# A change to a kernel

A Trainium2 kernel in raw Bass. Each change is traced through the code before it is run; then its result is given, and at the end why.

## The kernel

This version passes the check below. Parts that the changes do not touch are left out, as marked.

~~~python
from contextlib import ExitStack
import concourse.bass as bass
from concourse import mybir
ALU = mybir.AluOpType
ACT = mybir.ActivationFunctionType
F32 = mybir.dt.float32
F16 = mybir.dt.float16
U32 = mybir.dt.uint32
I32 = mybir.dt.int32
AX_X = mybir.AxisListType.X
P = 128
G = 4
Q, K, V, O = range(4)
EPS = 1e-5
X_UP = 4096.0
W_UP = 16384.0
# ... lines 17 to 31 stand in the diff
    _, S, _ = ctx_in.shape
    E = sim_matrix.shape[1]
    assert T == P and C == P and E == 16 and B % G == 0
    NG = B // G
    N = G * P
    X_LOADS = [0, G, 2 * G, B // 4, B // 2, 3 * B // 4, B]
    RSQRT_C = float(P) ** -0.5
    PAIRS = E // 2
    with ExitStack() as ctx:
        def sb(name, shape, dt=F32):
            return ctx.enter_context(nc.sbuf_tensor(name, shape, dt))
        def psum(name):
            return ctx.enter_context(nc.psum_tensor(name, [P, N], F32))
        def sem(name):
            return ctx.enter_context(nc.semaphore(name))
        x_all = sb("x_all", [P, B, C])
        ctx_g = sb("ctx_g", [S, G, C])
        w_hi = sb("w_hi", [P, 4, E, P], F16)
        w_lo = sb("w_lo", [P, 4, E, P], F16)
        stage = sb("stage", [P, 4, E, P])
# ... lines 52 to 61 stand in the diff
        iota_f = sb("iota_f", [P, E])
        minus_half = sb("minus_half", [P, G])
# ... lines 64 to 86 left out
        score_scale = sb("score_scale", [P, 1])
        out_scale = sb("out_scale", [P, 1])
# ... lines 89 to 109 left out
        x2T = sb("x2T", [P, N])
# ... lines 111 to 116 left out
        gate_e = sb("gate_e", [P, G, E])
        fb0 = sb("fb0", [P, G, E])
# ... lines 119 to 125 stand in the diff
        kT = sb("kT", [P, N])
        vT = sb("vT", [P, N])
        v_sb = sb("v_sb", [P, G, P])
        nmax_c = sb("nmax_c", [P, G])
        pc = sb("pc", [P, G, P])
        sum_c = sb("sum_c", [P, G])
# ... lines 132 to 139 stand in the diff
        m1 = psum("m1")
        x_in = [sem(f"x_in{c}") for c in range(len(X_LOADS) - 1)]
# ... lines 142 to 157 left out
        lo_done = sem("lo_done")
# ... lines 159 to 163 left out
        xnT_sb = sem("xnT_sb")
# ... lines 165 to 173 left out
        vx_sb = sem("vx_sb")
# ... lines 175 to 177 left out
        x1_done = sem("x1_done")
# ... lines 179 to 192 left out
        w_ready = sem("w_ready")
        wT_ps = sem("wT_ps")
# ... lines 195 to 213 stand in the diff
        cmax_done = sem("cmax_done")
        cexp_done = sem("cexp_done")
        rsum_c_done = sem("rsum_c_done")
        rs_d_done = sem("rs_d_done")
# ... lines 218 to 255 stand in the diff
            else:
                wait(eng, used, (E - 1) * g + e + 1)
        def before(g, e, slots):
            return (g, e - slots) if e >= slots else (g - 1, E + e - slots)
        def rows(t, g, b):
            return t[:, bass.ds(G * g + b, 1), :].rearrange("p a c -> p (a c)")
        def tok(b):
            return slice(b * P, (b + 1) * P)
        HIGH_AT = [(-1, 2), (-1, 4), (-1, 8), (0, 1)]
        LOW_AT = [(-1, 7), (-1, 9), (-1, 10), (0, 3)]
        @block.sync
        def _(sp):
# ... lines 268 to 270 left out
            def load_x(c):
                seqs = slice(X_LOADS[c], X_LOADS[c + 1])
                sp.dma_start(x_all[:, seqs, :], x_v[:, seqs, :]).then_inc(x_in[c], 16)
            load_x(0)
            sp.dma_start(ctx_g[:], c_v[:, 0:G, :]).then_inc(ctx_loaded, 16)
            sp.dma_start(wq_sb[:], Wq).then_inc(kq_in, 16)
            sp.dma_start(wk_sb[:], Wk).then_inc(kq_in, 16)
            for m, w in enumerate((q_proj, k_proj, v_proj, o_proj)):
                sp.dma_start(stage[:, m], w.rearrange("e c h -> c e h")).then_inc(proj_in[m], 16)
# ... lines 280 to 283 left out
            def load_context(g):
                sp.wait_ge(ctxT_ps, g)
                sp.dma_start(ctx_g[:], c_v[:, bass.ds(G * g, G), :]).then_inc(ctx_loaded, 16)
            def weight_rows(g):
                wait(sp, wT_sb, g + 1)
                sp.dma_start(w_rows[bass.ds(g, 1)].rearrange("a r n -> (a r) n"), wT[:]).then_inc(w_rows_in, 16)
                wait(sp, w_rows_in, 16 * g + 16)
            def spread(g, j, ring, done, full_done):
                wait(sp, full_done, E * g + 2 * (j - W_SLOTS + 1))
                src = w_rows[bass.ds(g, 1), 2 * G * j:2 * G * (j + 1), :].rearrange("a r n -> (a r n)")
                sp.dma_start(ring[:, j % W_SLOTS].rearrange("p e n -> p (e n)"),
                             src.partition_broadcast(P)).then_inc(done[j % W_SLOTS], 16)
# ... lines 296 to 314 stand in the diff
                        load_context(g1 + 1)
                    if s == 9 and has(g2):
                        weight_rows(g2)
                        for j in range(3):
# ... lines 319 to 325 stand in the diff
                    if s == 15:
                        spread_q(g2, 5)
            passes(sp, body)
            sp.wait_ge(out_stored, 16 * NG)
        @block.gpsimd
        def _(pool):
            nc.gpsimd.memset(ident[:], 0.0).then_inc(pool_set, 1)
            nc.gpsimd.memset(ones[:], 1.0)
            nc.gpsimd.memset(w_new[:], 0.0)
# ... lines 335 to 343 left out
            def first_rstd(g):
# ... lines 345 to 351 left out
                nc.gpsimd.tensor_tensor(shift1[:], shift1[:], rstd1[:], ALU.mult).then_inc(rstd1_step, 1)
            def second_rstd(g):
# ... lines 354 to 356 left out
                nc.gpsimd.tensor_scalar(rstd2[:], mv2[:, :, 1], EPS, None, ALU.add).then_inc(rstd2_step, 1)
# ... lines 358 to 360 left out
                nc.gpsimd.tensor_tensor(shift2[:], shift2[:], rstd2[:], ALU.mult).then_inc(rstd2_step, 1)
            def second_norm(g):
                wait(pool, rnorm_done, g)
                nc.gpsimd.tensor_scalar(norm2[:], mv2[:, :, 1], float(C), None, ALU.mult).then_inc(norm_step, 1)
# ... lines 365 to 367 left out
                nc.gpsimd.tensor_tensor(norm2[:], norm2[:], rstd2[:], ALU.mult).then_inc(norm_step, 1)
            def zq_low(g, e):
# ... lines 370 to 397 stand in the diff
            act.dma_start(gx[:], g_xattn.partition_broadcast(P)).then_inc(small_in, 16)
            act.dma_start(gf[:], g_ffn.partition_broadcast(P)).then_inc(small_in, 16)
# ... lines 400 to 407 left out
            nc.scalar.activation(exp_0[:], tanh_f[:], ACT.Exp)
            act.wait_ge(prep_pe, 2)
            nc.scalar.activation(m_kq[:], acc[Q][:, 0:P], ACT.Copy).then_inc(m_kq_done, 1)
            nc.scalar.activation(wvT[:], acc[K][:, 0:P], ACT.Copy, scale=tanh_x[:]).then_inc(wvT_done, 1)
            def weight_high(m):
                act.wait_ge(prep_dve, 5)
                nc.scalar.activation(w_hi[:, m], stage[:, m], ACT.Copy, scale=w_up[:, m:m + 1]).then_inc(hi_done, 1)
            def zq_high(g, e):
                wait(act, zq_full_done, E * g + e + 1)
# ... lines 417 to 429 stand in the diff
                    if s == E - 1 and has(i):
                        wait(act, cscore_ps, i)
                        wait(act, v_tok_ps, i)
                        for m, dst in enumerate((qT, kT, vT)):
                            wait(act, acc_ps[m], i + 1)
                            nc.scalar.activation(dst[:], acc[m][:], ACT.Copy,
# ... lines 436 to 443 stand in the diff
                        nc.scalar.activation(v_sb[:].rearrange("p b h -> p (b h)"), m0[:],
                                             ACT.Copy).then_inc(v_tok_sb, 1)
                    if s == 1 and has(g2):
                        wait(act, rstd2_step, 3 * g2 + 3)
                        wait(act, x2T_ps, g2)
                        for b in range(G):
# ... lines 450 to 469 stand in the diff
                        for b in range(G):
                            last = nc.scalar.activation(xn[:, b, :], rows(x_all, g1, b), ACT.Identity,
                                                        bias=shift1[:, b:b + 1], scale=rstd1[:, b:b + 1])
                        last.then_inc(xn_done, 1)
                    if s == 4 and has(gc):
                        wait(act, cpT_ps, gc + 1)
                        wait(act, oT_ps, gc)
                        nc.scalar.activation(pcT[:], m1[:], ACT.Copy).then_inc(cpT_sb, 1)
                    if s == 5 and has(g1):
                        wait(act, xnT_ps, g1 + 1)
                        wait(act, xscore_ps, g1)
                        nc.scalar.activation(xnT[:], m0[:], ACT.Copy).then_inc(xnT_sb, 1)
                    if s == 5 and has(g2):
                        wait(act, gate_arg_done, g2 + 1)
                        nc.scalar.activation(gate_e[:], gate_arg[:], ACT.Exp).then_inc(gate_exp, 1)
                    if s == 6 and has(g1):
                        wait(act, ctxT_ps, g1 + 1)
                        wait(act, vx_ps, g1)
                        nc.scalar.activation(ctxT[:], m1[:, 0:G * S], ACT.Copy).then_inc(ctxT_sb, 1)
                    if s == 7 and has(g1):
# ... lines 490 to 503 stand in the diff
                        wait(act, rsum_x_done, g1)
                        for b in range(G):
                            last = nc.scalar.activation(px[:, b, :], m1[:, b * S:(b + 1) * S], ACT.Exp,
                                                        bias=nmax_x[:, b:b + 1],
                                                        accum_out=sum_x[:, b:b + 1])
                        last.then_inc(xexp_done, 1)
                    if s == 10 and has(g1):
                        wait(act, vx_ps, g1 + 1)
                        wait(act, att_ps, g1)
                        nc.scalar.activation(vx[:], m0[0:S, :], ACT.Copy).then_inc(vx_sb, 1)
                    if s == 11 and has(g2):
                        wait(act, x2T_sb, g2 + 1)
                        wait(act, zq_full_done, E * g2)
                        nc.scalar.activation(x2T_p[:], x2T[:], ACT.Copy).then_inc(x2T_moved, 1)
                    if s == 12 and has(g1):
# ... lines 519 to 526 stand in the diff
            def stats(g, src, bn, mv, done):
                for b in range(G):
                    last = nc.vector.bn_stats(bn[:, b, :], rows(src, g, b))
                last.then_inc(done, 1)
                wait(dve, done, 2 * g + 1)
                for b in range(G):
                    last = nc.vector.bn_aggr(mv[:, b, :], bn[:, b, :])
                last.then_inc(done, 1)
            def setup():
                dve.wait_ge(small_in, 16 * 5)
                nc.vector.tensor_tensor(sim_sq[:], sim_sb[:], sim_sb[:], ALU.mult).then_inc(prep_dve, 1)
# ... lines 538 to 540 left out
                nc.vector.tensor_copy(sim_sq[:], acc[V][:, 0:E]).then_inc(prep_dve, 1)
# ... lines 542 to 594 left out
            def gate_mask(g):
# ... lines 596 to 601 left out
                nc.vector.scalar_tensor_tensor(out=gate_arg[:], in0=logit[:], scalar=0.0,
                                               in1=gate_max[:].unsqueeze(2).broadcast_to([P, G, E]),
                                               op0=ALU.max, op1=ALU.subtract).then_inc(gate_arg_done, 1)
# ... lines 605 to 609 left out
                link(nc.vector.tensor_tensor(fb1[:], iota_b, top_at[:, :, 1:2].broadcast_to([P, G, E]),
                                             ALU.is_equal), 5)
                link(nc.vector.tensor_tensor(fb0[:], fb0[:], fb1[:], ALU.add), 6)
                link(nc.vector.tensor_tensor(fb0[:], fb0[:], inactive[:].unsqueeze(2).broadcast_to([P, G, E]),
                                             ALU.mult), 7)
                link(nc.vector.scalar_tensor_tensor(out=mask[:], in0=logit[:], scalar=0.0, in1=fb0[:],
                                                    op0=ALU.is_gt, op1=ALU.add), EXP_AT)
            def gate_softmax(g):
                def link(ins, n):
                    ins.then_inc(gate_step, 1)
                    dve.wait_ge(gate_step, GATE_STEPS * g + n)
                wait(dve, gate_exp, g + 1)
# ... lines 622 to 629 stand in the diff
                if e == 0:
                    wait(dve, x2T_moved, g + 1)
                if e % 2 == 0:
                    j = e // 2
                    wait(dve, wq_in[j % W_SLOTS], 16 * (PAIRS // W_SLOTS * g + j // W_SLOTS + 1))
# ... lines 635 to 665 stand in the diff
                    weight_max(Q)
# ... lines 667 to 674 stand in the diff
                        nc.vector.tensor_reduce(nmax_c[:], m1[:].rearrange("p (b t) -> p b t", b=G), AX_X,
                                                ALU.max, negate=True).then_inc(cmax_done, 1)
                        wait(dve, cmax_done, 2 * gc + 1)
                        nc.vector.tensor_scalar(nmax_c[:], nmax_c[:], score_scale[:], None,
                                                ALU.mult).then_inc(cmax_done, 1)
                    if s == 3 and has(gc):
                        wait(dve, cexp_done, gc + 1)
                        nc.vector.reciprocal(rsum_c[:], sum_c[:]).then_inc(rsum_c_done, 1)
                    if s == 3 and has(g2):
                        wait(dve, norm_step, 3 * g2 + 3)
                        nc.vector.tensor_scalar(rnorm2[:], norm2[:], 1e-12, X_UP, ALU.max,
                                                ALU.mult).then_inc(rnorm_done, 1)
# ... lines 687 to 694 left out
                    if s == 9 and has(g1):
                        wait(dve, xscore_ps, g1 + 1)
                        wait(dve, xexp_done, g1)
                        nc.vector.tensor_reduce(nmax_x[:], m1[:, 0:G * S].rearrange("p (b t) -> p b t", b=G),
                                                AX_X, ALU.max, negate=True).then_inc(xmax_done, 1)
                    if s == 9 and first:
                        weight_max(K)
                    if s == 10 and has(g1 + 1):
                        first_stats(g1 + 1)
                    if s == 11 and has(g1):
                        wait(dve, xexp_done, g1 + 1)
# ... lines 706 to 724 stand in the diff
                        for b in range(G):
                            last = nc.vector.scalar_tensor_tensor(
                                out=rows(x_all, g1, b), in0=m1[:, tok(b)], scalar=rsum_x[:, b:b + 1],
                                in1=rows(x_all, g1, b), op0=ALU.mult, op1=ALU.add)
                        last.then_inc(x1_done, 1)
                    if s == 15 and has(g1):
                        wait(dve, x1_done, g1 + 1)
                        wait(dve, rstd2_step, 3 * g1)
                        wait(dve, norm_step, 3 * g1)
                        stats(g1, x_all, bn2, mv2, bn2_done)
# ... lines 735 to 747 stand in the diff
        def _(pe):
            pe.wait_ge(kq_in, 16 * 2)
            nc.tensor.matmul(acc[Q][:, 0:P], wk_sb[:], wq_sb[:], start=True, stop=True).then_inc(prep_pe, 1)
            pe.wait_ge(consts, 1)
            pe.wait_ge(small_in, 16 * 5)
            nc.tensor.transpose(acc[K][:, 0:P], wv_sb[:], ident[:]).then_inc(prep_pe, 1)
            pe.wait_ge(prep_dve, 1)
            nc.tensor.matmul(acc[V][:, 0:E], ones[:], sim_sq[:], start=True, stop=True).then_inc(prep_pe, 1)
            def share_weight_max():
                pe.wait_ge(wmax_done, 4)
                pe.wait_ge(prep_dve, 3)
                nc.tensor.transpose(acc[V][0:4, 0:P], wmax[:], ident[:]).then_inc(wmax_ps, 1)
                pe.wait_ge(prep_chain, 4)
# ... lines 761 to 767 stand in the diff
                wait_zq_low(pe, i, s)
                for m in (Q, K, V):
                    if s == 0:
                        wait(pe, acc_sb[m], i)
                    for n, (w, half) in enumerate(((w_hi, 0), (w_lo, 0), (w_hi, 1))):
                        last = nc.tensor.matmul(acc[m][:], w[:, m, s, :], zq[:, half, s % Z_SLOTS, :],
                                                start=(s == 0 and n == 0), stop=(s == E - 1 and n == 2))
                        if (m, n) in SMALL_AT:
                            small_product(i, s, SMALL_AT.index((m, n)))
                    if s == E - 1:
# ... lines 778 to 799 stand in the diff
                                            start=True, stop=True)
                    if b == G - 1:
                        last.then_inc(logit_ps, 1)
                if s == 9 and has(g1):
                    if b == 0:
                        wait(pe, xnT_sb, g1 + 1)
                        wait(pe, kxT_sb, g1 + 1)
                    last = nc.tensor.matmul(m1[:, b * S:(b + 1) * S], xnT[:, tok(b)],
# ... lines 808 to 816 stand in the diff
                        experts(i, s)
# ... lines 818 to 840 stand in the diff
                        for b in range(G):
                            last = nc.tensor.transpose(m0[:, tok(b)], x2[:, b, :], ident[:])
                        last.then_inc(x2T_ps, 1)
                    if s == 4 and has(gc):
                        wait(pe, cexp_done, gc + 1)
                        for b in range(G):
                            last = nc.tensor.transpose(m1[:, tok(b)], pc[:, b, :], ident[:])
                        last.then_inc(cpT_ps, 1)
                    if s == 5 and has(g1):
                        wait(pe, xn_done, g1 + 1)
                        wait(pe, logit_read, cap(i + 2))
                        for b in range(G):
                            last = nc.tensor.transpose(m0[:, tok(b)], xn[:, b, :], ident[:])
                        last.then_inc(xnT_ps, 1)
# ... lines 855 to 900 stand in the diff
                            last = nc.tensor.transpose(m1[0:S, tok(b)], px[:, b, :], ident[:])
                        last.then_inc(pxT_ps, 1)
                    if s == 14 and has(g1):
                        wait(pe, pxT_sb, g1 + 1)
                        wait(pe, vx_sb, g1 + 1)
                        for b in range(G):
# ... lines 907 to 912 stand in the diff
def kernel(**inputs):
    import numpy as _np
# ... lines 915 to 927 left out
~~~

## The check

Each version is built for the chip and then run in the instruction-level simulator with its race detector on. The run must end, and the outputs must be finite and agree with the reference within bounds. A version can fail by a data race, a semaphore race, a deadlock, NaN or inf, wrong values, a read of memory that it has not written, or a refusal by the build. The simulator fills memory that was never written with NaN and refuses most reads of bytes that still belong to an earlier tile.

## Change 1, to the kernel above

~~~diff
--- before.py
+++ after.py
@@ -17,15 +17,14 @@
 W_SLOTS = 4
 F_SLOTS = 4
 Z_SLOTS = 8
+G_SLOTS = 3
 LEAD = 4
 O_READY = 7
-O_EARLY = {8: (0,), 9: (1,), 10: (2,), 11: (3,), 12: (4,), 13: (5,), 14: (6,), 15: (7,)}
-O_LATE = {0: (8,), 1: (9,), 2: (10, 11), 3: (12, 13), 4: (14,), 5: (15,)}
-O_FIRST = 11
+Y_FIRST = 8
 GATE_STEPS = 12
 EXP_AT = 8
-Q_LOW_DVE = (0, 4, 11, 12)
-O_LOW_DVE = (1, 6, 9)
+QUAD = 4
+PAIRS_Y = 8
 def flamingo_gated_moe_attention(nc, x, ctx_in, g_xattn, g_ffn, Wk, Wq, Wv, sim_matrix, gates,
                                  q_proj, k_proj, v_proj, o_proj, out):
     B, T, C = x.shape
@@ -52,10 +51,6 @@
         zq = sb("zq", [P, 2, Z_SLOTS, N], F16)
         zq_full = sb("zq_full", [P, F_SLOTS, N])
         wq_bc = sb("wq_bc", [P, W_SLOTS, 2, N])
-        zo = stage[:, 0:2].rearrange("p m e c -> p (m e c)").bitcast(F16).rearrange(
-            "p (h k n) -> p h k n", h=2, k=Z_SLOTS)
-        wo_bc = stage[:, 2:4].rearrange("p m e c -> p (m e c)").rearrange("p (k e n) -> p k e n", k=W_SLOTS, e=2)
-        zo_full = sb("zo_full", [P, F_SLOTS, N])
         ident = sb("ident", [P, P])
         ones = sb("ones", [P, P])
         iota_i = sb("iota_i", [P, E], I32)
@@ -119,7 +114,8 @@
         fb1 = sb("fb1", [P, G, E])
         mask = sb("mask", [P, G, E])
         wsum = sb("wsum", [P, G])
-        w_new = sb("w_new", [P, 2, E, G])
+        w_new = sb("w_new", [P, G_SLOTS, 2, E, G])
+        w_out = sb("w_out", [P, 2, E, G])
         wT = sb("wT", [E * G, P])
         w_rows = nc.dram_tensor("w_rows", [NG, E * G, P], F32, kind="Internal").ap()
         qT = sb("qT", [P, N])
@@ -132,8 +128,10 @@
         rsum_c = sb("rsum_c", [P, G])
         rs_d = sb("rs_d", [P, G])
         pcT = sb("pcT", [P, N])
-        outT = sb("outT", [P, N])
-        acc = [psum("acc_q"), psum("acc_k"), psum("acc_v"), psum("acc_o")]
+        oT = sb("oT", [P, 2, 2, N], F16)
+        y_end = sb("y_end", [P, 4, QUAD, P])
+        acc = [psum("acc_q"), psum("acc_k"), psum("acc_v")]
+        y0 = psum("y0")
         x2T_p = psum("x2T_p")
         oT_p = psum("oT_p")
         m0 = psum("m0")
@@ -195,19 +193,12 @@
         wT_sb = sem("wT_sb")
         w_rows_in = sem("w_rows_in")
         wq_in = [sem(f"wq_in{k}") for k in range(W_SLOTS)]
-        wo_in = [sem(f"wo_in{k}") for k in range(W_SLOTS)]
         zq_full_done = sem("zq_full_done")
         zq_hi_done = sem("zq_hi_done")
         zq_lo_pool = sem("zq_lo_pool")
-        zq_lo_dve = sem("zq_lo_dve")
         zq_used = sem("zq_used")
-        zo_full_done = sem("zo_full_done")
-        zo_hi_done = sem("zo_hi_done")
-        zo_lo_pool = sem("zo_lo_pool")
-        zo_lo_dve = sem("zo_lo_dve")
-        zo_used = sem("zo_used")
-        acc_ps = [sem("q_ps"), sem("k_ps"), sem("v_ps"), sem("out_ps")]
-        acc_sb = [sem("q_sb"), sem("k_sb"), sem("vT_sb"), sem("outT_sb")]
+        acc_ps = [sem("q_ps"), sem("k_ps"), sem("v_ps")]
+        acc_sb = [sem("q_sb"), sem("k_sb"), sem("vT_sb")]
         v_tok_ps = sem("v_tok_ps")
         v_tok_sb = sem("v_tok_sb")
         cscore_ps = sem("cscore_ps")
@@ -218,38 +209,42 @@
         cpT_ps = sem("cpT_ps")
         cpT_sb = sem("cpT_sb")
         oT_ps = sem("oT_ps")
-        out_tok_ps = sem("out_tok_ps")
-        out_done = sem("out_done")
+        oT_hi_done = sem("oT_hi_done")
+        oT_lo_done = sem("oT_lo_done")
+        w_out_done = sem("w_out_done")
+        y_ps = sem("y_ps")
+        y_added = sem("y_added")
+        y_end_ps = sem("y_end_ps")
+        y_end_scaled = sem("y_end_scaled")
+        y_end_added = sem("y_end_added")
         block = ctx.enter_context(nc.Block())
         def wait(eng, s, count):
-            if not isinstance(count, int) or count > 0:
+            if count > 0:
                 eng.wait_ge(s, count)
         def cap(groups):
-            return min(groups, NG) if isinstance(groups, int) else groups
+            return min(groups, NG)
         def has(g):
-            return not isinstance(g, int) or 0 <= g < NG
+            return 0 <= g < NG
         def passes(eng, body):
             for i in range(-2, NG + 2):
                 body(i)
         def zq_at(i, s):
             g, e = (i, s + LEAD) if s < E - LEAD else (i + 1, s - E + LEAD)
             return [(g, e)] if has(g) else []
-        def zo_at(i, s):
-            late = [(i - 2, e) for e in O_LATE.get(s, ())] if has(i - 2) else []
-            return late + ([(i - 1, e) for e in O_EARLY.get(s, ())] if has(i - 1) else [])
-        def out_at(i, s):
-            g, e = (i - 1, s - O_FIRST) if s >= O_FIRST else (i - 2, s + E - O_FIRST)
-            return [(g, e)] if has(g) else []
-        def wait_low(eng, g, e, on_dve, pool_sem, dve_sem):
-            if e in on_dve:
-                wait(eng, dve_sem, len(on_dve) * g + on_dve.index(e) + 1)
-            else:
-                n = E - len(on_dve)
-                wait(eng, pool_sem, n * g + e - sum(d < e for d in on_dve) + 1)
+        Y_BANKS = (y0, oT_p)
+        END_Y_BANKS = ((acc[Q], acc[K]), (acc[V], x2T_p))
+        END_BANKS = ((y0, oT_p, m0, m1), (acc[Q], acc[K], acc[V], x2T_p))
+        def end_fill(g, p):
+            return g == NG - 2 and p >= PAIRS_Y // 2
+        def y_at(i, s):
+            if s % 2 == 1 or i >= NG:
+                return []
+            g, p = (i - 1, (s - Y_FIRST) // 2) if s >= Y_FIRST else (i - 2, (s + E - Y_FIRST) // 2)
+            return [(g, p)] if has(g) else []
+        def y_banks(g, p):
+            return END_Y_BANKS[p % 2] if end_fill(g, p) else Y_BANKS
         def wait_zq_low(eng, g, e):
-            wait_low(eng, g, e, Q_LOW_DVE, zq_lo_pool, zq_lo_dve)
-        def wait_zo_low(eng, g, e):
-            wait_low(eng, g, e, O_LOW_DVE, zo_lo_pool, zo_lo_dve)
+            wait(eng, zq_lo_pool, E * g + e + 1)
         def wait_used(eng, g, e, used, last):
             if e == E - 1:
                 wait(eng, last, g + 1)
@@ -296,19 +291,16 @@
             def spread_q(g, j):
                 if has(g):
                     spread(g, j, wq_bc, wq_in, zq_full_done)
-            def spread_o(g, j):
-                if has(g):
-                    if isinstance(g, int) and g == 0 and j == 0:
-                        sp.wait_ge(lo_done, 4)
-                    spread(g, j, wo_bc, wo_in, zo_full_done)
             def store(g):
-                wait(sp, out_done, g + 1)
+                if g < NG - 1:
+                    wait(sp, y_added, 8 * PAIRS_Y * (g + 1))
+                else:
+                    wait(sp, y_added, 8 * PAIRS_Y * g + 4 * PAIRS_Y)
+                    wait(sp, y_end_added, 4 * PAIRS_Y)
                 sp.dma_start(o_v[:, bass.ds(G * g, G), :], x_all[:, bass.ds(G * g, G), :]).then_inc(out_stored, 16)
             def body(i):
                 g1, g2, gc, gd = i + 2, i + 1, i - 1, i - 2
                 for s in range(E):
-                    if s % 2 == 1:
-                        spread_o(gc, s // 2)
                     if s in (2, 4):
                         spread_q(i, PAIRS - 2 + s // 4)
                     if s == 7 and has(g1 + 1):
@@ -319,7 +311,7 @@
                             spread_q(g2, j)
                     if s == 12:
                         spread_q(g2, 3)
-                    if s == 13 and has(gd):
+                    if s == 8 and has(gd):
                         store(gd)
                     if s == 14:
                         spread_q(g2, 4)
@@ -370,28 +362,31 @@
                 wait(pool, zq_hi_done, E * g + e + 1)
                 nc.gpsimd.tensor_tensor(zq[:, 1, e % Z_SLOTS, :], zq_full[:, e % F_SLOTS, :],
                                         zq[:, 0, e % Z_SLOTS, :], ALU.subtract).then_inc(zq_lo_pool, 1)
-            def zo_low(g, e):
-                wait(pool, zo_hi_done, E * g + e + 1)
-                nc.gpsimd.tensor_tensor(zo[:, 1, e % Z_SLOTS, :], zo_full[:, e % F_SLOTS, :],
-                                        zo[:, 0, e % Z_SLOTS, :], ALU.subtract).then_inc(zo_lo_pool, 1)
+            def y_end_add(k):
+                g = NG - 1
+                for j in range(QUAD):
+                    for b in range(2):
+                        n = 2 * (QUAD * k + j) + b
+                        wait(pool, y_end_scaled, 2 * k + b + 1)
+                        wait(pool, y_end_added, n - 1)
+                        nc.gpsimd.tensor_tensor(rows(x_all, g, 2 + b), y_end[:, 2 * (k % 2) + b, j, :],
+                                                rows(x_all, g, 2 + b), ALU.add).then_inc(y_end_added, 1)
             def body(i):
                 g1, g2 = i + 2, i + 1
-                if isinstance(i, int) and i == -2:
+                if i == -2:
                     first_rstd(0)
                     setup_norms()
                 for s in range(E):
                     if s == 0 and has(g2):
                         second_rstd(g2)
                     for g, e in zq_at(i, s):
-                        if e not in Q_LOW_DVE:
-                            zq_low(g, e)
-                    for g, e in zo_at(i, s):
-                        if e not in O_LOW_DVE:
-                            zo_low(g, e)
+                        zq_low(g, e)
                     if s == 1 and has(g2):
                         second_norm(g2)
                     if s == 11 and has(g1 + 1):
                         first_rstd(g1 + 1)
+                    if i == NG and s >= E - QUAD:
+                        y_end_add(s - E + QUAD)
             passes(pool, body)
         @block.scalar
         def _(act):
@@ -417,13 +412,18 @@
                 wait_used(act, *before(g, e, Z_SLOTS), zq_used, acc_ps[V])
                 nc.scalar.activation(zq[:, 0, e % Z_SLOTS, :], zq_full[:, e % F_SLOTS, :],
                                      ACT.Copy).then_inc(zq_hi_done, 1)
-            def zo_high(g, e):
-                if isinstance(g, int) and g == 0 and e == 0:
-                    act.wait_ge(lo_done, 4)
-                wait(act, zo_full_done, E * g + e + 1)
-                wait_used(act, *before(g, e, Z_SLOTS), zo_used, acc_ps[O])
-                nc.scalar.activation(zo[:, 0, e % Z_SLOTS, :], zo_full[:, e % F_SLOTS, :],
-                                     ACT.Copy).then_inc(zo_hi_done, 1)
+            def y_end_scale(k):
+                g = NG - 1
+                wait(act, w_out_done, 2 * g + 2)
+                for b in range(2):
+                    wait(act, y_end_ps, QUAD * k + 2 + b + 1)
+                    wait(act, y_end_added, 2 * QUAD * (k - 2) + 2 * QUAD)
+                    for j in range(QUAD):
+                        e = QUAD * k + j
+                        last = nc.scalar.activation(y_end[:, 2 * (k % 2) + b, j, :],
+                                                    END_BANKS[k % 2][2 + b][:, tok(j)], ACT.Copy,
+                                                    scale=w_out[:, g % 2, e, 2 + b:3 + b])
+                    last.then_inc(y_end_scaled, 1)
             def body(i):
                 g1, g2, gc, gd = i + 2, i + 1, i - 1, i - 2
                 for s in range(E):
@@ -436,8 +436,6 @@
                                                  scale=1.0 / (X_UP * W_UP)).then_inc(acc_sb[m], 1)
                     for g, e in zq_at(i, s):
                         zq_high(g, e)
-                    for g, e in zo_at(i, s):
-                        zo_high(g, e)
                     if s == 0 and has(gc):
                         wait(act, v_tok_ps, gc + 1)
                         wait(act, oT_ps, gc)
@@ -450,20 +448,20 @@
                             last = nc.scalar.activation(x2[:, b, :], rows(x_all, g2, b), ACT.Identity,
                                                         bias=shift2[:, b:b + 1], scale=rstd2[:, b:b + 1])
                         last.then_inc(x2_done, 1)
-                    if s == 2 and has(gc):
-                        wait(act, cmax_done, 2 * gc + 2)
-                        wait(act, cpT_ps, gc)
-                        wait(act, rsum_c_done, gc)
-                        for b in range(G):
-                            last = nc.scalar.activation(pc[:, b, :], m1[:, tok(b)], ACT.Exp,
-                                                        bias=nmax_c[:, b:b + 1], scale=score_scale[:],
-                                                        accum_out=sum_c[:, b:b + 1])
-                        last.then_inc(cexp_done, 1)
                     if s == 2 and has(g2):
                         wait(act, x2T_ps, g2 + 1)
                         wait(act, x2T_moved, g2)
                         wait(act, logit_ps, g2)
                         nc.scalar.activation(x2T[:], m0[:], ACT.Copy, scale=X_UP).then_inc(x2T_sb, 1)
+                    if s == 2 and has(gc):
+                        wait(act, cmax_done, 2 * gc + 2)
+                        wait(act, cpT_ps, gc)
+                        wait(act, rsum_c_done, gc)
+                        for b in range(G):
+                            last = nc.scalar.activation(pc[:, b, :], m1[:, tok(b)], ACT.Exp,
+                                                        bias=nmax_c[:, b:b + 1], scale=score_scale[:],
+                                                        accum_out=sum_c[:, b:b + 1])
+                        last.then_inc(cexp_done, 1)
                     if s == 3 and has(g1):
                         wait(act, rstd1_step, 3 * g1 + 3)
                         wait(act, xnT_ps, g1)
@@ -490,14 +488,14 @@
                         wait(act, kxT_ps, g1 + 1)
                         wait(act, xscore_ps, g1)
                         nc.scalar.activation(kxT[:], m1[:, 0:G * S], ACT.Copy, scale=RSQRT_C).then_inc(kxT_sb, 1)
+                    if s == Y_FIRST and has(gc):
+                        wait(act, oT_ps, gc + 1)
+                        wait(act, y_ps, PAIRS_Y * (gc - 1))
+                        nc.scalar.activation(oT[:, gc % 2, 0, :], oT_p[:], ACT.Copy).then_inc(oT_hi_done, 1)
                     if s == 8 and has(g2):
                         wait(act, wT_ps, g2 + 1)
                         wait(act, w_rows_in, 16 * g2)
                         nc.scalar.activation(wT[:], m0[0:E * G, 0:P], ACT.Copy).then_inc(wT_sb, 1)
-                    if s == 10 and has(gd):
-                        wait(act, acc_ps[O], gd + 1)
-                        wait(act, out_tok_ps, gd)
-                        nc.scalar.activation(outT[:], acc[O][:], ACT.Copy).then_inc(acc_sb[O], 1)
                     if s == 10 and has(g1):
                         wait(act, xmax_done, g1 + 1)
                         wait(act, pxT_ps, g1)
@@ -519,8 +517,10 @@
                         wait(act, pxT_ps, g1 + 1)
                         wait(act, att_ps, g1)
                         nc.scalar.activation(pxT[:], m1[0:S, :], ACT.Copy).then_inc(pxT_sb, 1)
-                    if isinstance(i, int) and (i, s) in HIGH_AT:
+                    if (i, s) in HIGH_AT:
                         weight_high(HIGH_AT.index((i, s)))
+                    if i == NG and s >= E - QUAD:
+                        y_end_scale(s - E + QUAD)
             passes(act, body)
         @block.vector
         def _(dve):
@@ -622,8 +622,8 @@
                 link(nc.vector.tensor_tensor(mask[:], gate_e[:], mask[:], ALU.mult), EXP_AT + 1)
                 link(nc.vector.reduce_sum(wsum[:], mask[:], AX_X), EXP_AT + 2)
                 link(nc.vector.reciprocal(wsum[:], wsum[:]), EXP_AT + 3)
-                wait(dve, wT_ps, g)
-                nc.vector.tensor_tensor(w_new[:, 0].rearrange("p e b -> p b e"), mask[:],
+                wait(dve, w_out_done, 2 * (g - G_SLOTS) + 2)
+                nc.vector.tensor_tensor(w_new[:, g % G_SLOTS, 0].rearrange("p e b -> p b e"), mask[:],
                                         wsum[:].unsqueeze(2).broadcast_to([P, G, E]), ALU.mult).then_inc(w_ready, 1)
                 dve.sem_inc(gate_step, 1)
             def zq_scale(g, e):
@@ -635,31 +635,43 @@
                 wait_zq_low(dve, *before(g, e, F_SLOTS))
                 nc.vector.tensor_tensor(zq_full[:, e % F_SLOTS, :], wq_bc[:, e // 2 % W_SLOTS, e % 2], x2T_p[:],
                                         ALU.mult).then_inc(zq_full_done, 1)
-            def zo_scale(g, e):
-                if e == 0:
-                    wait(dve, oT_ps, g + 1)
-                if e % 2 == 0:
-                    j = e // 2
-                    wait(dve, wo_in[j % W_SLOTS], 16 * (PAIRS // W_SLOTS * g + j // W_SLOTS + 1))
-                wait_zo_low(dve, *before(g, e, F_SLOTS))
-                nc.vector.tensor_tensor(zo_full[:, e % F_SLOTS, :], wo_bc[:, e // 2 % W_SLOTS, e % 2], oT_p[:],
-                                        ALU.mult).then_inc(zo_full_done, 1)
-            def zq_low(g, e):
-                wait(dve, zq_hi_done, E * g + e + 1)
-                nc.vector.tensor_tensor(zq[:, 1, e % Z_SLOTS, :], zq_full[:, e % F_SLOTS, :],
-                                        zq[:, 0, e % Z_SLOTS, :], ALU.subtract).then_inc(zq_lo_dve, 1)
-            def zo_low(g, e):
-                wait(dve, zo_hi_done, E * g + e + 1)
-                nc.vector.tensor_tensor(zo[:, 1, e % Z_SLOTS, :], zo_full[:, e % F_SLOTS, :],
-                                        zo[:, 0, e % Z_SLOTS, :], ALU.subtract).then_inc(zo_lo_dve, 1)
+            def out_weights(g):
+                wait(dve, rsum_c_done, g + 1)
+                nc.vector.tensor_scalar(rs_d[:], rsum_c[:], out_scale[:], None, ALU.mult).then_inc(w_out_done, 1)
+                wait(dve, w_out_done, 2 * g + 1)
+                wait(dve, y_added, 8 * PAIRS_Y * (g - 1))
+                nc.vector.tensor_tensor(w_out[:, g % 2], w_new[:, g % G_SLOTS, 0],
+                                        rs_d[:].unsqueeze(1).broadcast_to([P, E, G]), ALU.mult).then_inc(w_out_done, 1)
+            def oT_low(g):
+                wait(dve, oT_hi_done, g + 1)
+                nc.vector.tensor_tensor(oT[:, g % 2, 1, :], oT_p[:], oT[:, g % 2, 0, :],
+                                        ALU.subtract).then_inc(oT_lo_done, 1)
+            def y_add(g, k, seqs, banks, first):
+                for j in range(QUAD):
+                    for b, bank in zip(seqs, banks):
+                        e = QUAD * k + j
+                        wait(dve, y_added, first - 1)
+                        nc.vector.scalar_tensor_tensor(
+                            out=rows(x_all, g, b), in0=bank[:, tok(j)], scalar=w_out[:, g % 2, e, b:b + 1],
+                            in1=rows(x_all, g, b), op0=ALU.mult, op1=ALU.add).then_inc(y_added, 1)
+                        first += 1
+            def y_pair_add(g, p):
+                wait(dve, w_out_done, 2 * g + 2)
+                wait(dve, y_ps, PAIRS_Y * g + p + 1)
+                seqs = (0, 1) if p % 2 == 0 else (2, 3)
+                y_add(g, p // 2, seqs, y_banks(g, p), 8 * (PAIRS_Y * g + p))
+            def y_end_add(k):
+                g = NG - 1
+                wait(dve, w_out_done, 2 * g + 2)
+                wait(dve, y_end_ps, QUAD * k + 2)
+                y_add(g, k, (0, 1), END_BANKS[k % 2], 8 * (PAIRS_Y * g + k))
             def first_stats(g):
-                if isinstance(g, int):
-                    dve.wait_ge(x_in[max(c for c, first in enumerate(X_LOADS) if first <= g * G)], 16)
+                dve.wait_ge(x_in[max(c for c, first in enumerate(X_LOADS) if first <= g * G)], 16)
                 wait(dve, rstd1_step, 3 * g)
                 stats(g, x_all, bn1, mv1, bn1_done)
             def body(i):
                 g1, g2, gc, gd = i + 2, i + 1, i - 1, i - 2
-                first, second = isinstance(i, int) and i == -2, isinstance(i, int) and i == -1
+                first, second = i == -2, i == -1
                 if first:
                     first_stats(0)
                     setup()
@@ -667,8 +679,6 @@
                 for s in range(E):
                     for g, e in zq_at(i, s):
                         zq_scale(g, e)
-                    for g, e in zo_at(i, s):
-                        zo_scale(g, e)
                     if s == 1 and has(gc):
                         wait(dve, cscore_ps, gc + 1)
                         wait(dve, cexp_done, gc)
@@ -706,19 +716,18 @@
                         nc.vector.reciprocal(rsum_x[:], sum_x[:]).then_inc(rsum_x_done, 1)
                     if s == 11 and first:
                         weight_max(V)
-                    if s == 12 and has(gd):
-                        wait(dve, out_tok_ps, gd + 1)
-                        wait(dve, rs_d_done, gd + 1)
-                        for b in range(G):
-                            last = nc.vector.scalar_tensor_tensor(
-                                out=rows(x_all, gd, b), in0=m0[:, tok(b)], scalar=rs_d[:, b:b + 1],
-                                in1=rows(x_all, gd, b), op0=ALU.mult, op1=ALU.add)
-                        last.then_inc(out_done, 1)
-                    if s == 12 and has(gc):
-                        wait(dve, rsum_c_done, gc + 1)
-                        wait(dve, out_done, gc)
-                        nc.vector.tensor_scalar(rs_d[:], rsum_c[:], out_scale[:], None,
-                                                ALU.mult).then_inc(rs_d_done, 1)
+                    if s == O_READY and has(gc) and i < NG:
+                        out_weights(gc)
+                    if s == Y_FIRST and has(gc):
+                        oT_low(gc)
+                    for g, p in y_at(i, s - 1):
+                        y_pair_add(g, p)
+                    if i == NG and s in (1, 2, 8, 9):
+                        y_pair_add(gd, PAIRS_Y // 2 + (1, 2, 8, 9).index(s))
+                    if i == NG and s == 10:
+                        out_weights(gc)
+                    if i == NG and s >= E - QUAD:
+                        y_end_add(s - E + QUAD)
                     if s == 14 and has(g1):
                         wait(dve, att_ps, g1 + 1)
                         wait(dve, rsum_x_done, g1 + 1)
@@ -735,13 +744,7 @@
                     if s == 15 and first:
                         weight_max(O)
                         setup_weights()
-                    for g, e in zq_at(i, s):
-                        if e in Q_LOW_DVE:
-                            zq_low(g, e)
-                    for g, e in zo_at(i, s):
-                        if e in O_LOW_DVE:
-                            zo_low(g, e)
-                    if isinstance(i, int) and (i, s) in LOW_AT:
+                    if (i, s) in LOW_AT:
                         weight_low(LOW_AT.index((i, s)))
             passes(dve, body)
         @block.tensor
@@ -761,7 +764,7 @@
                 pe.wait_ge(wvT_done, 1)
                 nc.tensor.matmul(acc[K][:, 0:4], ones[0:4, :], wmax_d[:], start=True, stop=True).then_inc(wmax_ps, 1)
             def experts(i, s):
-                if isinstance(i, int) and i == 0 and s == 0:
+                if i == 0 and s == 0:
                     pe.wait_ge(lo_done, 3)
                     pe.wait_ge(wmax_ps, 2)
                     pe.wait_ge(prep_chain, 5)
@@ -778,22 +781,49 @@
                         last.then_inc(acc_ps[m], 1)
                 if s < E - 1:
                     last.then_inc(zq_used, 1)
-            def out_expert(g, e):
-                if isinstance(g, int) and g == 0 and e == 0:
-                    pe.wait_ge(lo_done, 4)
-                wait_zo_low(pe, g, e)
-                if e == 0:
-                    wait(pe, acc_sb[O], g)
-                for n, (w, half) in enumerate(((w_hi, 0), (w_lo, 0), (w_hi, 1))):
-                    last = nc.tensor.matmul(acc[O][:], w[:, O, e, :], zo[:, half, e % Z_SLOTS, :],
-                                            start=(e == 0 and n == 0), stop=(e == E - 1 and n == 2))
-                last.then_inc(acc_ps[O] if e == E - 1 else zo_used, 1)
+            def y_chunk(g, k, b, bank):
+                for n, (half, w) in enumerate(((0, w_hi), (0, w_lo), (1, w_hi))):
+                    last = nc.tensor.matmul(bank[:], oT[:, g % 2, half, tok(b)],
+                                            w[:, O, QUAD * k:QUAD * (k + 1), :].rearrange("p e c -> p (e c)"),
+                                            start=(n == 0), stop=(n == 2))
+                return last
+            def y_pair(g, p):
+                if p == 0:
+                    if g == 0:
+                        pe.wait_ge(lo_done, 4)
+                    pe.wait_ge(oT_hi_done, g + 1)
+                    pe.wait_ge(oT_lo_done, g + 1)
+                done = 8 * (PAIRS_Y * g + p)
+                if not end_fill(g, p):
+                    wait(pe, y_added, done)
+                elif p < PAIRS_Y // 2 + 2:
+                    for m in ((Q, K), (V,))[p % 2]:
+                        wait(pe, acc_sb[m], NG)
+                    wait(pe, zq_full_done, E * NG)
+                else:
+                    wait(pe, y_added, done - 8)
+                for b, bank in zip((0, 1) if p % 2 == 0 else (2, 3), y_banks(g, p)):
+                    last = y_chunk(g, p // 2, b, bank)
+                last.then_inc(y_ps, 1)
+            def y_end(k):
+                g = NG - 1
+                if k == 0:
+                    wait(pe, oT_hi_done, NG)
+                    wait(pe, oT_lo_done, NG)
+                    wait(pe, y_added, 8 * (PAIRS_Y * g - PAIRS_Y // 2))
+                elif k == 1:
+                    wait(pe, y_added, 8 * PAIRS_Y * g)
+                else:
+                    wait(pe, y_added, 8 * (PAIRS_Y * g + k - 1))
+                    wait(pe, y_end_scaled, 2 * (k - 1))
+                for b in range(G):
+                    y_chunk(g, k, b, END_BANKS[k % 2][b]).then_inc(y_end_ps, 1)
             SMALL_AT = [(Q, 1), (K, 0), (K, 2), (V, 1)]
             def small_product(i, s, b):
                 g1, g2 = i + 2, i + 1
                 if s == 4 and has(g2):
                     if b == 0:
-                        if isinstance(i, int) and i == -1:
+                        if i == -1:
                             pe.wait_ge(prep_dve, 4)
                         wait(pe, x2T_sb, g2 + 1)
                     last = nc.tensor.matmul(m0[:, b * E:(b + 1) * E], x2T[:, tok(b)], sn[:],
@@ -808,9 +838,15 @@
                                             kxT[:, b * S:(b + 1) * S], start=True, stop=True)
                     if b == G - 1:
                         last.then_inc(xscore_ps, 1)
+            def scores(g, i):
+                wait(pe, acc_sb[K], g + 1)
+                wait(pe, x1_done, cap(i + 2))
+                for b in range(G):
+                    done = nc.tensor.matmul(m1[:, tok(b)], qT[:, tok(b)], kT[:, tok(b)], start=True, stop=True)
+                done.then_inc(cscore_ps, 1)
             def body(i):
                 g1, g2, gc, gd = i + 2, i + 1, i - 1, i - 2
-                if isinstance(i, int) and i == -1:
+                if i == -1:
                     share_weight_max()
                 for s in range(E):
                     if has(i):
@@ -818,23 +854,19 @@
                     else:
                         for b in range(G):
                             small_product(i, s, b)
-                    for g, e in out_at(i, s):
-                        out_expert(g, e)
+                    end = i == NG
+                    if s == 0 and end:
+                        scores(gc, i)
                     if s == 0 and has(gc):
                         wait(pe, acc_sb[V], gc + 1)
-                        wait(pe, out_done, i - 2)
-                        if isinstance(i, int):
-                            wait(pe, vx_sb, cap(i + 2))
-                        for b in range(G):
-                            last = nc.tensor.transpose(m0[:, tok(b)], vT[:, tok(b)], ident[:])
-                        last.then_inc(v_tok_ps, 1)
-                    if s == 1 and has(gc):
-                        wait(pe, acc_sb[K], gc + 1)
-                        wait(pe, x1_done, cap(i + 2))
-                        for b in range(G):
-                            last = nc.tensor.matmul(m1[:, tok(b)], qT[:, tok(b)], kT[:, tok(b)],
-                                                    start=True, stop=True)
-                        last.then_inc(cscore_ps, 1)
+                        wait(pe, vx_sb, cap(i + 2))
+                        for b in range(G):
+                            done = nc.tensor.transpose(m0[:, tok(b)], vT[:, tok(b)], ident[:])
+                        done.then_inc(v_tok_ps, 1)
+                    if end and s < 2:
+                        y_pair(gd, PAIRS_Y // 2 + s)
+                    if s == 1 and has(gc) and not end:
+                        scores(gc, i)
                     if s == 2 and has(g2):
                         wait(pe, x2_done, g2 + 1)
                         wait(pe, v_tok_sb, cap(i))
@@ -855,46 +887,42 @@
                     if s == O_READY and has(gc):
                         wait(pe, v_tok_sb, gc + 1)
                         wait(pe, cpT_sb, gc + 1)
-                        wait(pe, zo_full_done, E * gc)
+                        wait(pe, y_added, 8 * (PAIRS_Y * gc - (PAIRS_Y // 2 if end else 0)))
                         for b in range(G):
                             last = nc.tensor.matmul(oT_p[:, tok(b)], v_sb[:, b, :], pcT[:, tok(b)],
                                                     start=True, stop=True)
                         last.then_inc(oT_ps, 1)
+                    if end and s in (8, 9):
+                        y_pair(gd, PAIRS_Y - 10 + s)
+                    if end and s >= E - QUAD:
+                        y_end(s - E + QUAD)
                     if s == 6 and has(g1):
                         wait(pe, ctx_loaded, 16 * g1 + 16)
                         wait(pe, cpT_sb, cap(i))
-                        if isinstance(i, int):
-                            wait(pe, x1_done, cap(i + 2))
+                        wait(pe, x1_done, cap(i + 2))
                         for b in range(G):
                             last = nc.tensor.transpose(m1[:, b * S:(b + 1) * S], ctx_g[:, b, :],
                                                        ident[0:S, 0:S])
                         last.then_inc(ctxT_ps, 1)
                     if s == 7 and has(g1):
-                        if isinstance(i, int) and i == -2:
+                        if i == -2:
                             pe.wait_ge(m_kq_done, 1)
                         wait(pe, ctxT_sb, g1 + 1)
                         nc.tensor.matmul(m1[:, 0:G * S], m_kq[:], ctxT[:], start=True, stop=True).then_inc(kxT_ps, 1)
                     if s == 8 and has(g2):
                         wait(pe, w_ready, g2 + 1)
                         wait(pe, xnT_sb, cap(i + 3))
-                        nc.tensor.transpose(m0[:, 0:P], w_new[:].rearrange("p h e b -> p (h e b)"),
+                        nc.tensor.transpose(m0[:, 0:P], w_new[:, g2 % G_SLOTS].rearrange("p h e b -> p (h e b)"),
                                             ident[:]).then_inc(wT_ps, 1)
                     if s == 10 and has(g1):
-                        if isinstance(i, int) and i == -2:
+                        if i == -2:
                             pe.wait_ge(wvT_done, 1)
                         wait(pe, wT_sb, cap(i + 2))
-                        if isinstance(i, int):
-                            wait(pe, xnT_sb, g1 + 1)
+                        wait(pe, xnT_sb, g1 + 1)
                         for b in range(G):
                             last = nc.tensor.matmul(m0[0:S, tok(b)], ctxT[:, b * S:(b + 1) * S], wvT[:],
                                                     start=True, stop=True)
                         last.then_inc(vx_ps, 1)
-                    if s == 12 and has(gd):
-                        wait(pe, acc_sb[O], gd + 1)
-                        wait(pe, vx_sb, cap(i + 3))
-                        for b in range(G):
-                            last = nc.tensor.transpose(m0[:, tok(b)], outT[:, tok(b)], ident[:])
-                        last.then_inc(out_tok_ps, 1)
                     if s == 12 and has(g1):
                         wait(pe, xexp_done, g1 + 1)
                         for b in range(G):
@@ -907,6 +935,8 @@
                             last = nc.tensor.matmul(m1[:, tok(b)], pxT[:, tok(b)], vx[:, tok(b)],
                                                     start=True, stop=True)
                         last.then_inc(att_ps, 1)
+                    for g, p in y_at(i, s):
+                        y_pair(g, p)
             passes(pe, body)
 _INS = ['x', 'ctx_1024', 'g_xattn', 'g_ffn', 'L0_xattn_Wk', 'L0_xattn_Wq', 'L0_xattn_Wv', 'L0_ffn_sim_matrix',
         'L0_ffn_gates', 'L0_ffn_q_proj', 'L0_ffn_k_proj', 'L0_ffn_v_proj', 'L0_ffn_o_proj']
~~~

### Trace

1. Hunks, in order.
- Constants: `G_SLOTS=3`, `Y_FIRST=8`, `QUAD=4`, `PAIRS_Y=8`; the O_* and *_LOW_DVE lists go.
- Buffers: `zo`, `wo_bc`, `zo_full`, `outT` go; `w_new` gets 3 slots; `w_out`, `oT` (f16), `y_end` are new; bank `acc_o` becomes `y0`.
- Semaphores: the zo and out ones go; `oT_hi_done`, `oT_lo_done`, `w_out_done`, `y_ps`, `y_added` and the three `y_end_*` come.
- Helpers: `y_at`, `end_fill`, `y_banks`; zq low counts are on `zq_lo_pool` only.
- SP: no `spread_o`; the store is at s=8 on `y_added`.
- Pool: all zq lows, plus `y_end_add`.
- ACT: `y_end_scale`, the high half of oT, a reorder at s=2, no outT.
- DVE: `out_weights`, `oT_low`, `y_add`, end adds; no zo work.
- PE: `y_chunk`, `y_pair`, `y_end`; `scores` is moved for i=NG; m0 loses its output transpose.

2. Space. PSUM holds acc×3, y0, x2T_p, oT_p, m0, m1: 8 banks of 2 KiB, exactly the eight available. SBUF per partition: removed 8192+2048, added 4096+8192+1024+512, so 3584 bytes net. B is not given, so no total can be formed.

3. Arithmetic. Formerly O used w as lhsT and `zo` as rhs, giving [c, tok]. Now `oT[..., tok(b)]` is lhsT and four experts of w are rhs, giving [tok, 4·128], 512 fp32 columns, one bank. The factor `w_out = w_new * rsum_c * out_scale` is per token, and `scalar=w_out[:, g % 2, e, b:b + 1]` is [P,1]. Experts 4k+j sit at `tok(j)`. The algebra matches the old product. Each bank group opens with start on n=0 and is alone in its bank.

4. Operand legality. `oT_low` has one PSUM input and one f16 SBUF input, with f16 SBUF output. `y_add` has one PSUM input. The Trainium skill's PSUM page allows VectorE one PSUM tensor input; both comply. Pool's `y_end_add` touches only `y_end` and `x_all`, both SBUF. ACT writes the f16 result to SBUF.

5. Is each pair issued once? Group g: at i=g+1, s=8,10,12,14 give p=0..3; at i=g+2, s=0,2,4,6 give p=4..7. DVE uses `y_at(i, s - 1)`, so it works at odd s; s=0 passes -1, and -1%2 is 1, giving an empty list. For i=NG `y_at` is empty; the explicit calls cover p=4,5 (PE s=0,1; DVE s=1,2) and p=6,7 (PE and DVE s=8,9). Group NG-1 takes `y_end` k=0..3. DVE counts: each pair adds 8, a group 64, the last group 32. `store` waits 64(g+1), or 64g+32 with `y_end_added` 32; Pool's n runs 0..31. These agree.

6. Do the adds into x_all race? Sequences alternate within a pair, so add n reads nothing newer than what add n-2 wrote. `wait(dve, y_added, first - 1)` with first=n requires adds 0..n-2 complete. Closed. Pool's `n - 1` is the same scheme.

7. Bank reuse in steady state. Pair p waits `y_added >= 8*(8g+p)`, so every earlier read of y0 and oT_p is done. The O_READY matmul into oT_p waits 64·gc, that is, all of group gc-1, whose p=7 add is at DVE s=7. DVE reaches it after `out_weights(gc)`, which needs `rsum_c_done` (DVE s=3) and y of group gc-2: no cycle. Pair 0 overwrites oT_p after `oT_hi_done` and `oT_lo_done`. oT slot g%2 is rewritten after `y_ps >= 8*(g-1)`, so the readers of g-2 are finished; DVE's low half inherits this through `oT_hi_done`.

8. w_new: the old `wait(dve, wT_ps, g)` is gone. Could slot g%3 be overwritten while PE transposes group g-3? DVE has waited `wq_in` in `zq_scale(g-3)`. That DMA follows `w_rows_in`, the wT DMA, `wT_sb` and `wT_ps` of g-3. Closed transitively. DVE's own read is covered by `w_out_done >= 2*(g-3)+2`, done at i=g-2, one pass before the write at i=g-1. For g=2 the count is 0; for g=3 it is 2. RAW for `out_weights` follows the same `w_ready` chain.

9. rs_d and w_out. Between rs_d and its use stands `wait(dve, w_out_done, 2 * g + 1)`. The slot of w_out waits 64(g-1), all readers of g-2. rs_d's next write follows the adds, which waited `2*g+2`.

10. Removed m0 traffic. v_tok waited `out_done` and the output transpose waited `vx_sb`. With that m0 tenant gone, v_tok at i in steady state needs for m0 only the vx copy of group i+1: `vx_sb, cap(i + 2)` remains.

11. zq lows on Pool. Order over (i,s) is e=4..15 of group i, then 0..3 of i+1, monotone, so `E*g+e+1` is the right count. Pool's s=0 `second_rstd(i+1)` needs DVE's stats at s=15 of i-1. That DVE step needs only the low of (i-1,15), issued by Pool at s=11. Pool's s=11 `first_rstd` needs DVE s=10, whose scale e=14 needs low e=10 from Pool s=6. No cycle.

12. Steady-state deadlock. DVE s=8 waits ACT s=8, which waits PE s=7. PE's s=8 pair waits DVE s=8. DVE s=9 needs PE s=9 scores, then pair 0; PE s=10 waits those adds. DVE s=14 needs att at PE s=14, issued before that step's pair; PE's pair 2 at s=12 is added at DVE s=13. The ACT swap at s=2: x2T waits PE s=2, which needs x2 from ACT s=1 and v_tok_sb from s=0; pc then waits DVE s=1. PE's s=2 pair waits DVE s=1, whose inputs come from PE s=0 and s=1. SP's s=8 store waits DVE s=7, and the wq pairs for e≤11 were issued by then. Nothing closes a loop.

13. i=NG. `scores(NG-1)` at s=0 overwrites m1: its last reader, pcT of NG-2, was waited by PE at O_READY (`cpT_sb`). Pair 4 goes to acc Q and K after `acc_sb` = NG. Pair 5 goes to acc V and x2T_p after `acc_sb[V]` and `zq_full_done` 16·NG. Pairs 6 and 7 wait `done - 8`: 8(8g+5) covers pair 4, 8(8g+6) covers pair 5. O_READY waits 8(8·gc-4), pairs 0..3 of NG-2, the last readers of oT_p. PE s=8 needs only DVE s=1 adds; DVE s=8 then finds pair 6. `out_weights(NG-1)` runs at s=10.

14. `y_end`. k=0 uses y0, oT_p, m0, m1: closed by y_added 8(8g-4), the oT waits, and `v_tok_sb` and `cpT_sb` at s=7. k=1 uses the other four after 64g. k=2 waits 8(8g+1) and `y_end_scaled` 2; k=3 waits 8(8g+2) and 4. `y_end_ps` grows 4 per k: DVE waits 4k+2, ACT 4k+3 and 4k+4. `y_end` slot k%2 is rewritten at k=2 after `y_end_added` 8, at k=3 after 16, matching eight Pool adds each. Could Pool read x_all rows 2,3 before x1? `y_end_scaled` follows `w_out_done`, after DVE waited `x1_done`.

15. First use. `y_pair(0,0)` waits `lo_done` 4, which follows `weight_low(O)` at (0,3). The hidden setup lines could name `acc[O]`; the printed PE setup writes only Q, K and V. The w_new memset covers all slots; its ordering lines are left out.

16. Forecast. No fault was found. The riskiest access is reuse of the acc, m0 and m1 banks for `y_end` and the last pairs; `wait(pe, y_added, 8 * PAIRS_Y * g)` with the `acc_sb`, `v_tok_sb` and `cpT_sb` waits closes it. What remains uncertain is unseen lines and the SBUF total. A pass is expected.

Verdict before the run: it passes the check (chance of passing: 85 in 100).

### Result

The version passed the check.

## Why change 1 passed

A near version deadlocked:

~~~text
DeadlockException: Deadlock detected!
simulate(): machine quiescent with 10 timeline(s) still parked — deadlock:
  Core 0: PE waits for ACT, ACT waits for PE.
  Core 0: PE is stuck at I-8162 (EventSemaphore, just before kernel.py:786): oT_hi_done (Sem188) is 0 and must be >= 1. ACT I-1654 (Activation, kernel.py:498) would add 1, but comes 2 instructions after I-1651, where ACT is stuck; 15 more instructions would add to it.
  Core 0: ACT is stuck at I-1651 (EventSemaphore, just before kernel.py:494): wT_ps (Sem161) is 2 and must be >= 3. PE I-8171 (Matmult, kernel.py:917) would add 1, but comes 8 instructions after I-8162, where PE is stuck; 13 more instructions would add to it.
[cut]
~~~

From that version to this one:

~~~diff
--- before.py
+++ after.py
@@ -489,12 +489,12 @@
                         wait(act, xscore_ps, g1)
                         nc.scalar.activation(kxT[:], m1[:, 0:G * S], ACT.Copy, scale=RSQRT_C).then_inc(kxT_sb, 1)
+                    if s == Y_FIRST and has(gc):
+                        wait(act, oT_ps, gc + 1)
+                        wait(act, y_ps, PAIRS_Y * (gc - 1))
+                        nc.scalar.activation(oT[:, gc % 2, 0, :], oT_p[:], ACT.Copy).then_inc(oT_hi_done, 1)
                     if s == 8 and has(g2):
                         wait(act, wT_ps, g2 + 1)
                         wait(act, w_rows_in, 16 * g2)
                         nc.scalar.activation(wT[:], m0[0:E * G, 0:P], ACT.Copy).then_inc(wT_sb, 1)
-                    if s == Y_FIRST and has(gc):
-                        wait(act, oT_ps, gc + 1)
-                        wait(act, y_ps, PAIRS_Y * (gc - 1))
-                        nc.scalar.activation(oT[:, gc % 2, 0, :], oT_p[:], ACT.Copy).then_inc(oT_hi_done, 1)
                     if s == 10 and has(g1):
                         wait(act, xmax_done, g1 + 1)
@@ -855,6 +855,4 @@
                         for b in range(G):
                             small_product(i, s, b)
-                    for g, p in y_at(i, s):
-                        y_pair(g, p)
                     end = i == NG
                     if s == 0 and end:
@@ -938,4 +936,6 @@
                                                     start=True, stop=True)
                         last.then_inc(att_ps, 1)
+                    for g, p in y_at(i, s):
+                        y_pair(g, p)
             passes(pe, body)
 _INS = ['x', 'ctx_1024', 'g_xattn', 'g_ffn', 'L0_xattn_Wk', 'L0_xattn_Wq', 'L0_xattn_Wv', 'L0_ffn_sim_matrix',
~~~

The likeliest break was step s=8 of pass i=1. There PE needs ACT's `oT_hi_done`, while ACT needs PE's `wT_ps` for group 2.

In the near version PE ran `y_pair(0, 0)` before the `w_new` transpose. ACT ran the `wT` copy before the `oT` high copy. The message shows the cycle: PE stuck with `oT_hi_done` at 0 (needs 1), and ACT stuck with `wT_ps` at 2 (needs `g2 + 1` = 3). Each missing increment sits behind the other engine's stuck wait.

This version changes both orders. ACT's `if s == Y_FIRST and has(gc):` block now precedes its `wT` copy and waits on `oT_ps`, which PE gives at s=7, and on earlier pairs. PE's `for g, p in y_at(i, s): y_pair(g, p)` now follows the whole step, so the transpose is issued before the pair waits. For this cycle either move looks sufficient; each alone is not run.

The deciding rule, from the message and the code: a wait blocks everything behind it on its engine, so an increment queued behind it cannot satisfy it. The TensorE skill page agrees that ACT is strict FIFO and that matmuls keep program order.

On a chip. No chip run of this version is shown, and a pass in the simulator leaves that open.

The trace in hindsight. Step 12 decided it: "DVE s=8 waits ACT s=8, which waits PE s=7" is true because the `oT` copy now comes first on ACT. It never names the neighbouring `wT_ps` wait, where the near version locked, and step 16 ranks bank reuse as riskiest, so the real risk was reached only partly.

Step 11 is false in "needs only the low of (i-1,15)": `stats` at s=15 also waits on `x1_done`, `rstd2_step` and `norm_step`. The two Pool counts come from earlier Pool steps, so no cycle results.

The 3584-byte growth recounts correctly; the pass settles the SBUF total of step 2 and the hidden setup and memset ordering of step 15 for the simulator.

To carry over. When a change adds a handshake between two in-order engines at one pipeline step, list every wait of both engines in that step in issue order, and check that no needed increment sits behind a wait whose own increment is queued behind the wait that needs it.
